# The per-layer record of sizes and semaphores in a two-layer MoE and attention kernel, moved from a namespace built in a loop to a named class

A Trainium2 kernel in raw Bass, reviewed for correctness before it was run.

## The reference

~~~python
import numpy as np
import jax
import jax.numpy as jnp
def _softmax(x, axis=-1):
    return jax.nn.softmax(x, axis=axis)
def _gelu(x):
    return jax.nn.gelu(x, approximate=True)
def _silu(x):
    return jax.nn.silu(x)
def _sigmoid(x):
    return jax.nn.sigmoid(x)
def _layernorm(x, axis=-1, eps=1e-05):
    m = jnp.mean(x, axis=axis, keepdims=True)
    v = jnp.var(x, axis=axis, keepdims=True)
    return (x - m) / jnp.sqrt(v + eps)
def _scatter_add(tgt, idx, src, axis=0):
    return tgt.at[idx].add(src)
def _segment_sum(src, seg, n):
    return jax.ops.segment_sum(src, seg, n)
kernel_name = 'mk_conv_attn_hybrid_d2_conv_nhwc768_r4_fec9df'
def setup_inputs(seed: int=0):
    np.random.seed(seed)
    _w = jnp.asarray
    def _rec_inputs():
        import jax
        import jax.numpy as jnp
        _gk = jax.random.key(seed)
        x = -0.0004039 + 1 * jax.random.normal(jax.random.fold_in(_gk, 1), (4, 16, 16, 192), jnp.float32)
        return x
    x = _rec_inputs()
    def _L0_conv_setup():
        import jax, jax.numpy as jnp
        import numpy as np
        N_EXPERTS = 8
        TOP_K = 2
        HIDDEN = 192
        INTER = 512
        def _gelu(h):
            return jax.nn.gelu(h, approximate=False)
        key = jax.random.key(seed)
        ks = jax.random.split(key, 12)
        s_in = 1.0 / np.sqrt(HIDDEN)
        s_mid = 1.0 / np.sqrt(INTER)
        return {'x': jax.random.normal(ks[0], (4, 16, 16, HIDDEN), dtype=jnp.float32), 'gate_w': jax.random.normal(ks[1], (N_EXPERTS, HIDDEN), dtype=jnp.float32), 'fc1_w': jax.random.uniform(ks[2], (N_EXPERTS, INTER, HIDDEN), jnp.float32, -s_in, s_in), 'fc1_b': jax.random.uniform(ks[3], (N_EXPERTS, INTER), jnp.float32, -s_in, s_in), 'fc2_w': jax.random.uniform(ks[4], (N_EXPERTS, HIDDEN, INTER), jnp.float32, -s_mid, s_mid), 'fc2_b': jax.random.uniform(ks[5], (N_EXPERTS, HIDDEN), jnp.float32, -s_mid, s_mid), 'w1_w': jax.random.uniform(ks[6], (INTER, HIDDEN), jnp.float32, -s_in, s_in), 'w1_b': jax.random.uniform(ks[7], (INTER,), jnp.float32, -s_in, s_in), 'w3_w': jax.random.uniform(ks[8], (INTER, HIDDEN), jnp.float32, -s_in, s_in), 'w3_b': jax.random.uniform(ks[9], (INTER,), jnp.float32, -s_in, s_in), 'w2_w': jax.random.uniform(ks[10], (HIDDEN, INTER), jnp.float32, -s_mid, s_mid), 'w2_b': jax.random.uniform(ks[11], (HIDDEN,), jnp.float32, -s_mid, s_mid)}
    _L0_conv_all = _L0_conv_setup()
    _L0_conv_in = {k: v for k, v in _L0_conv_all.items() if k in ('gate_w', 'fc1_w', 'fc1_b', 'fc2_w', 'fc2_b', 'w1_w', 'w1_b', 'w3_w', 'w3_b', 'w2_w', 'w2_b')}
    del _L0_conv_all
    def _L1_attn_setup():
        import jax, jax.numpy as jnp
        import numpy as np
        HIDDEN = 192
        HEADS = 12
        HEAD_DIM = HIDDEN // HEADS
        SCALE = HEAD_DIM ** (-0.5)
        GAMMA = 0.5
        def _spa_mask(N: int, dtype) -> jnp.ndarray:
            NUM = N // 4
            rows = jnp.arange(N) % NUM
            cols = jnp.arange(N) % NUM
            return jnp.where(rows[:, None] == cols[None, :], jnp.asarray(GAMMA, dtype), jnp.asarray(1.0, dtype))
        key = jax.random.key(seed)
        k1, k2, k3, k4 = jax.random.split(key, 4)
        B, N, C = (2, 512, HIDDEN)
        x = jax.random.normal(k1, (B, N, C), dtype=jnp.float32)
        w_qkv = jax.random.normal(k2, (3 * C, C), dtype=jnp.float32) * 0.02
        w_out = jax.random.normal(k3, (C, C), dtype=jnp.float32) * 0.02
        b_out = jax.random.normal(k4, (C,), dtype=jnp.float32) * 0.02
        return {'x': x, 'w_qkv': w_qkv, 'w_out': w_out, 'b_out': b_out}
    _L1_attn_all = _L1_attn_setup()
    _L1_attn_in = {k: v for k, v in _L1_attn_all.items() if k in ('w_qkv', 'w_out', 'b_out')}
    del _L1_attn_all
    def _L1_ffn_setup():
        import jax, jax.numpy as jnp
        import numpy as np
        E = 16
        TOP_K = 2
        C = 192
        I = 384
        B, T = (8, 512)
        def _expert(x, wg_e, wu_e, wd_e):
            return jax.nn.silu(x @ wg_e) * (x @ wu_e) @ wd_e
        key = jax.random.key(seed)
        ks = jax.random.split(key, 9)
        s = 0.02
        return {'x': jax.random.normal(ks[0], (B, T, C), jnp.float32), 'w_gate': jax.random.normal(ks[1], (C, E), jnp.float32) * s, 'expert_bias': jnp.zeros((E,), jnp.float32), 'wg': jax.random.normal(ks[2], (E, C, I), jnp.float32) * s, 'wu': jax.random.normal(ks[3], (E, C, I), jnp.float32) * s, 'wd': jax.random.normal(ks[4], (E, I, C), jnp.float32) * s, 'swg': jax.random.normal(ks[5], (C, I), jnp.float32) * s, 'swu': jax.random.normal(ks[6], (C, I), jnp.float32) * s, 'swd': jax.random.normal(ks[7], (I, C), jnp.float32) * s}
    _L1_ffn_all = _L1_ffn_setup()
    _L1_ffn_in = {k: v for k, v in _L1_ffn_all.items() if k in ('w_gate', 'expert_bias', 'wg', 'wu', 'wd', 'swg', 'swu', 'swd')}
    del _L1_ffn_all
    return {'x': x, 'L0_conv_gate_w': _L0_conv_in['gate_w'], 'L0_conv_fc1_w': _L0_conv_in['fc1_w'], 'L0_conv_fc1_b': _L0_conv_in['fc1_b'], 'L0_conv_fc2_w': _L0_conv_in['fc2_w'], 'L0_conv_fc2_b': _L0_conv_in['fc2_b'], 'L0_conv_w1_w': _L0_conv_in['w1_w'], 'L0_conv_w1_b': _L0_conv_in['w1_b'], 'L0_conv_w3_w': _L0_conv_in['w3_w'], 'L0_conv_w3_b': _L0_conv_in['w3_b'], 'L0_conv_w2_w': _L0_conv_in['w2_w'], 'L0_conv_w2_b': _L0_conv_in['w2_b'], 'L1_attn_w_qkv': _L1_attn_in['w_qkv'], 'L1_attn_w_out': _L1_attn_in['w_out'], 'L1_attn_b_out': _L1_attn_in['b_out'], 'L1_ffn_w_gate': _L1_ffn_in['w_gate'], 'L1_ffn_expert_bias': _L1_ffn_in['expert_bias'], 'L1_ffn_wg': _L1_ffn_in['wg'], 'L1_ffn_wu': _L1_ffn_in['wu'], 'L1_ffn_wd': _L1_ffn_in['wd'], 'L1_ffn_swg': _L1_ffn_in['swg'], 'L1_ffn_swu': _L1_ffn_in['swu'], 'L1_ffn_swd': _L1_ffn_in['swd']}
def reference(x, L0_conv_gate_w, L0_conv_fc1_w, L0_conv_fc1_b, L0_conv_fc2_w, L0_conv_fc2_b, L0_conv_w1_w, L0_conv_w1_b, L0_conv_w3_w, L0_conv_w3_b, L0_conv_w2_w, L0_conv_w2_b, L1_attn_w_qkv, L1_attn_w_out, L1_attn_b_out, L1_ffn_w_gate, L1_ffn_expert_bias, L1_ffn_wg, L1_ffn_wu, L1_ffn_wd, L1_ffn_swg, L1_ffn_swu, L1_ffn_swd):
    import jax
    import jax.numpy as jnp
    def _L0_conv_ref(x, gate_w, fc1_w, fc1_b, fc2_w, fc2_b, w1_w, w1_b, w3_w, w3_b, w2_w, w2_b):
        import jax, jax.numpy as jnp
        import numpy as np
        N_EXPERTS = 8
        TOP_K = 2
        HIDDEN = 192
        INTER = 512
        def _gelu(h):
            return jax.nn.gelu(h, approximate=False)
        B, H, W, C = x.shape
        xf = x.reshape(-1, C)
        scores = jax.nn.softmax(xf @ gate_w.T, axis=-1)
        top_v, top_i = jax.lax.top_k(scores, TOP_K)
        top_v = top_v / jnp.sum(top_v, axis=-1, keepdims=True)
        out = jnp.zeros_like(xf)
        for e in range(N_EXPERTS):
            w_e = jnp.sum(jnp.where(top_i == e, top_v, 0.0), axis=-1)
            h = _gelu(xf @ fc1_w[e].T + fc1_b[e])
            y = h @ fc2_w[e].T + fc2_b[e]
            out = out + w_e[:, None] * y
        shared = _gelu(xf @ w1_w.T + w1_b) * (xf @ w3_w.T + w3_b) @ w2_w.T + w2_b
        return (out + shared).reshape(B, H, W, C)
    def _L1_attn_ref(x, w_qkv, w_out, b_out):
        import jax, jax.numpy as jnp
        import numpy as np
        HIDDEN = 192
        HEADS = 12
        HEAD_DIM = HIDDEN // HEADS
        SCALE = HEAD_DIM ** (-0.5)
        GAMMA = 0.5
        def _spa_mask(N: int, dtype) -> jnp.ndarray:
            NUM = N // 4
            rows = jnp.arange(N) % NUM
            cols = jnp.arange(N) % NUM
            return jnp.where(rows[:, None] == cols[None, :], jnp.asarray(GAMMA, dtype), jnp.asarray(1.0, dtype))
        B, N, C = x.shape
        H, D = (HEADS, HEAD_DIM)
        qkv = jnp.einsum('bnc,fc->bnf', x, w_qkv).reshape(B, N, 3, H, D)
        qkv = jnp.transpose(qkv, (2, 0, 3, 1, 4))
        q, k, v = (qkv[0], qkv[1], qkv[2])
        att = jax.nn.softmax(jnp.einsum('bhxd,bhyd->bhxy', q, k) * SCALE, axis=-1)
        mask = _spa_mask(N, att.dtype)
        att = jax.nn.softmax(att * mask, axis=-1)
        out = jnp.einsum('bhxy,bhyd->bhxd', att, v)
        out = jnp.transpose(out, (0, 2, 1, 3)).reshape(B, N, C)
        return jnp.einsum('bnc,oc->bno', out, w_out) + b_out
    def _L1_ffn_ref(x, w_gate, expert_bias, wg, wu, wd, swg, swu, swd):
        import jax, jax.numpy as jnp
        import numpy as np
        E = 16
        TOP_K = 2
        C = 192
        I = 384
        B, T = (8, 512)
        def _expert(x, wg_e, wu_e, wd_e):
            return jax.nn.silu(x @ wg_e) * (x @ wu_e) @ wd_e
        Bq, Tq, Cq = x.shape
        xf = x.reshape(-1, Cq)
        n_tok = xf.shape[0]
        shared = _expert(xf, swg, swu, swd)
        logits = xf @ w_gate + expert_bias
        probs = jax.nn.softmax(logits, axis=-1)
        topk_p, topk_i = jax.lax.top_k(probs, TOP_K)
        topk_p = topk_p / jnp.sum(topk_p, axis=-1, keepdims=True)
        comb = jnp.zeros((n_tok, E), xf.dtype).at[jnp.arange(n_tok)[:, None], topk_i].add(topk_p)
        routed = jnp.zeros_like(xf)
        for e in range(E):
            routed = routed + comb[:, e:e + 1] * _expert(xf, wg[e], wu[e], wd[e])
        return (shared + routed).reshape(Bq, Tq, Cq)
    def _gn(v, G=32, eps=1e-05):
        B_, H_, W_, C_ = v.shape
        g = v.reshape(B_, H_, W_, G, C_ // G)
        m = jnp.mean(g, axis=(1, 2, 4), keepdims=True)
        s = jnp.var(g, axis=(1, 2, 4), keepdims=True)
        return ((g - m) / jnp.sqrt(s + eps)).reshape(v.shape)
    def _ln_c(v, eps=1e-06):
        m = jnp.mean(v, axis=-1, keepdims=True)
        s = jnp.var(v, axis=-1, keepdims=True)
        return (v - m) / jnp.sqrt(s + eps)
    def _ln_t(v, eps=1e-05):
        m = jnp.mean(v, axis=-1, keepdims=True)
        s = jnp.var(v, axis=-1, keepdims=True)
        return (v - m) / jnp.sqrt(s + eps)
    def _to_tokens(v):
        B_, H_, W_, C_ = v.shape
        return v.reshape(B_, H_ * W_, C_)
    def _from_tokens(t, like):
        return t.reshape(like.shape)
    x = x + _L0_conv_ref(_gn(x), L0_conv_gate_w, L0_conv_fc1_w, L0_conv_fc1_b, L0_conv_fc2_w, L0_conv_fc2_b, L0_conv_w1_w, L0_conv_w1_b, L0_conv_w3_w, L0_conv_w3_b, L0_conv_w2_w, L0_conv_w2_b)
    t = _to_tokens(x)
    t = t + _L1_attn_ref(_ln_t(t), L1_attn_w_qkv, L1_attn_w_out, L1_attn_b_out)
    t = t + _L1_ffn_ref(_ln_t(t), L1_ffn_w_gate, L1_ffn_expert_bias, L1_ffn_wg, L1_ffn_wu, L1_ffn_wd, L1_ffn_swg, L1_ffn_swu, L1_ffn_swd)
    x = _from_tokens(t, x)
    return x
_drawn_inputs = setup_inputs
def setup_inputs(seed=0):
    import zlib
    import numpy as np
    out = dict(_drawn_inputs(seed))
    spreads = {'L1_ffn_expert_bias': (0.0, 0.8)}
    factors = {'L0_conv_fc1_b': 4.116,
     'L0_conv_w1_b': 6.713,
     'L0_conv_w3_b': 7.079,
     'L1_attn_w_qkv': 8.0,
     'L1_attn_w_out': 8.0,
     'L1_attn_b_out': 3.058,
     'L1_ffn_w_gate': 5.79,
     'L1_ffn_wg': 5.342,
     'L1_ffn_wu': 5.277,
     'L1_ffn_wd': 5.288,
     'L1_ffn_swg': 3.77,
     'L1_ffn_swu': 3.752,
     'L1_ffn_swd': 3.759}
    for name, (base, spread) in spreads.items():
        noise = np.random.default_rng([zlib.crc32(name.encode()), seed]).standard_normal(out[name].shape)
        drawn = base * np.exp(spread * noise) if base else spread * noise
        out[name] = jnp.asarray(drawn.astype(out[name].dtype))
    for name, factor in factors.items():
        out[name] = (out[name] * factor).astype(out[name].dtype)
    return out
~~~

## The kernel before

This version passed the check below.

Parts that the change does not touch are left out, as marked.

~~~python
from contextlib import ExitStack
from types import SimpleNamespace
import numpy as np
import concourse.bass as bass
from concourse import mybir
ALU = mybir.AluOpType
ACT = mybir.ActivationFunctionType
AXX = mybir.AxisListType.X
F32 = mybir.dt.float32
I32 = mybir.dt.int32
U32 = mybir.dt.uint32
P = 128
IMAGES, TOKENS_IMG = 4, 256
T = IMAGES * TOKENS_IMG
NT = T // P
C = 192
CH = 96
NCH = C // CH
GROUP = C // 32
HEADS, D = 12, 16
DV = D + 1
ROWG = 32
QKC = 2 * HEADS * ROWG // P
TOPK = 2
E0, I0 = 8, 512
E1, I1 = 16, 384
NB0 = TOPK * T // P + E0 - 1
NB1 = TOPK * T // P + E1 - 1
OUT_OF_BOUNDS = 4096
C_IDENT = 0
C_TRI = C_IDENT + P
C_IOTA = C_TRI + P
C_GAVG = C_IOTA + P
C_MASK = C_GAVG + CH
C_TOK1 = C_MASK + TOKENS_IMG
C_BLK = C_TOK1 + NT
C_SUBT = C_BLK + NB1 + 1
C_ALL = C_SUBT + NT * E1
def constants():
    c = np.zeros((P, C_ALL), np.float32)
    n = np.arange(P)
    c[:, C_IDENT:C_IDENT + P] = np.eye(P)
    c[:, C_TRI:C_TRI + P] = n[:, None] < n[None, :]
    c[:, C_IOTA:C_IOTA + P] = n[None, :]
    g = np.arange(CH) // GROUP
    c[:CH, C_GAVG:C_GAVG + CH] = (g[:, None] == g[None, :]) / GROUP
    k = np.arange(TOKENS_IMG)
    c[:, C_MASK:C_MASK + TOKENS_IMG] = np.where(n[:, None] % 64 == k[None, :] % 64, 0.5, 1.0)
    c[:, C_TOK1:C_TOK1 + NT] = P * np.arange(NT)[None, :] + n[:, None] + 1
    c[:, C_BLK:C_BLK + NB1 + 1] = P * np.arange(NB1 + 1)[None, :]
    e = np.arange(E1)
    c[:E1, C_SUBT:C_SUBT + NT * E1] = np.tile(e[:, None] < e[None, :], (1, NT))
    return c
def build(nc, d, out):
    with ExitStack() as ctx:
        def sb(name, shape, dt=F32):
            return ctx.enter_context(nc.sbuf_tensor(name, shape, dt))
        def sem(name):
            return ctx.enter_context(nc.semaphore(name))
        bank = ctx.enter_context(nc.psum_tensor("bank", [P, 8, 512], F32))
        xn_rows = [nc.dram_tensor(f"xn_rows{l}", [T, C], F32).ap() for l in range(2)]
        sum0 = nc.dram_tensor("sum0", [T, C], F32).ap()
        def by_tile(ap):
            return ap.rearrange("(j p) c -> p j c", p=P)
        const = sb("const", [P, C_ALL])
        ident = const[:, C_IDENT:C_IDENT + P]
        tri = const[:, C_TRI:C_TRI + P]
        iota = const[:, C_IOTA:C_IOTA + P]
        gavg = const[0:CH, C_GAVG:C_GAVG + CH]
        mask = const[:, C_MASK:C_MASK + TOKENS_IMG]
        tok1 = const[:, C_TOK1:C_TOK1 + NT]
        blk_start = const[:, C_BLK:C_BLK + NB1 + 1]
        ones = sb("ones", [P, P])
        w_first = sb("w_first", [P, E1 * NCH * 2 * I1])
        w_second = sb("w_second", [P, E1 * (I1 // P) * C])
        wg_up = w_first[0:CH, :].rearrange("p (e k g i) -> p e k g i", e=E1, k=NCH, g=2)
        fc1 = w_first[0:CH + 1, 0:E0 * NCH * I0].rearrange("p (e k i) -> p e k i", e=E0, k=NCH)
        fc2 = w_second[:, 0:E0 * (I0 // P) * C]
        o = E0 * NCH * I0
        w13 = w_first[0:CH, o:o + NCH * 2 * I0].rearrange("p (k g i) -> p k g i", k=NCH, g=2)
        o += NCH * 2 * I0
        w2 = w_first[:, o:o + (I0 // P) * C].rearrange("p (i c) -> p i c", c=C)
        o += (I0 // P) * C
        hid0 = w_first[:, o:o + (I0 // P) * T].rearrange("p (i t) -> p i t", t=T)
        o += (I0 // P) * T
        x_t = w_first[0:CH, o:o + NCH * T].rearrange("p (k t) -> p k t", t=T)
        o += NCH * T
        a_end = E1 * NCH * 2 * I1
        a = a_end - (NCH * QKC * P + NCH * C)
        wqk = w_first[0:CH, a:a + NCH * QKC * P].rearrange("p (k c m) -> p k c m", k=NCH, c=QKC)
        wv = w_first[0:CH, a + NCH * QKC * P:a_end].rearrange("p (k c) -> p k c", k=NCH)
        a -= NCH * TOKENS_IMG
        o_t = w_first[0:CH + 1, a:a + NCH * TOKENS_IMG].rearrange("p (k t) -> p k t", k=NCH)
        a -= 2 * C
        o_tok = w_first[:, a:a + 2 * C].rearrange("p (q c) -> p q c", q=2)
        a -= NT * HEADS * DV
        v_tok = w_first[:, a:a + NT * HEADS * DV].rearrange("p (j h d) -> p j h d", j=NT, h=HEADS)
        assert o <= a
        a -= QKC * T
        qk_t = w_first[:, a:a + QKC * T].rearrange("p (c t) -> p c t", c=QKC)
        per_expert = NCH * 2 * I1
        EARLY = a // per_expert
        LATE = E1 - 2
        hid1 = w_first[:, LATE * per_expert:].rearrange("p (i t) -> p i t", t=T)
        comb_t = w_second[0:E0 + 1, E0 * (I0 // P) * C:E0 * (I0 // P) * C + T]
        scratch = sb("scratch", [P, 4096])
        def scratch_at(o, *dims):
            n = int(np.prod(dims))
            ap = scratch[:, o:o + n]
            return ap.rearrange("p (a b) -> p a b", a=dims[0]) if len(dims) == 2 else ap.rearrange(
                "p (a b c) -> p a b c", a=dims[0], b=dims[1])
        x_tok = sb("x_tok", [P, NT, C])
        xn_tok = sb("xn_tok", [P, NT, C])
        xn_t = sb("xn_t", [CH + 1, NCH, T])
        chan_stats = sb("chan_stats", [CH, NCH * IMAGES, 6])
        chan_mv = sb("chan_mv", [CH, NCH * IMAGES, 2])
        grp_mean = sb("grp_mean", [CH, NCH * IMAGES])
        chan_dev = sb("chan_dev", [CH, NCH * IMAGES])
        grp_rstd = sb("grp_rstd", [CH, NCH * IMAGES])
        tok_stats = sb("tok_stats", [P, NT, 6])
        tok_mv = sb("tok_mv", [P, NT, 2])
        tok_rstd = sb("tok_rstd", [P, NT])
        gate_w = [sb("gate0", [CH, NCH, E0]), sb("gate1", [CH + 1, NCH, E1])]
        b13 = sb("b13", [P, 2, I0 // P])
        b2 = sb("b2", [E0 + 1, C])
        wo = sb("wo", [CH + 1, NCH, C])
        sh1 = sb("sh1", [CH, NCH, 2, I1])
        sh1d = sb("sh1d", [P, I1 // P, C])
        logit = sb("logit", [P, NT, E1])
        top8 = sb("top8", [P, NT, 8])
        top8i = sb("top8i", [P, NT, 8], U32)
        choice = sb("choice", [P, NT, TOPK])
        gap = sb("gap", [P, NT])
        gap_e = sb("gap_e", [P, NT])
        gap_1 = sb("gap_1", [P, NT])
        weight = sb("weight", [P, TOPK, NT])
        picked = sb("picked", [P, TOPK, NT, E1])
        comb = sb("comb", [P, NT, E0 + 1])
        comb_a = sb("comb_a", [P, NT, E0])
        before = sb("before", [P, NT + 1, E1])
        count_i = sb("count_i", [E1, 1], I32)
        count_i2 = sb("count_i2", [E1, 1], I32)
        padded = sb("padded", [E1, 1])
        padded_b = sb("padded_b", [E1, P])
        ended = sb("ended", [E1, NB1 + 1])
        blk_expert = sb("blk_expert", [1, NB1 + 1], I32)
        at_pick = sb("at_pick", [P, NT, E1])
        slot = sb("slot", [P, TOPK, NT])
        slot_i = sb("slot_i", [P, TOPK * NT], I32)
        slot_j = sb("slot_j", [P, 2, TOPK * NT], I32)
        slot_f = sb("slot_f", [P, 2, TOPK * NT])
        at_place = scratch_at(0, TOPK * NT, P)
        in_blk = scratch_at(TOPK * NT * P, TOPK * NT, 2, NB1 + 1)
        eq_blk = scratch_at(TOPK * NT * (P + 2 * NB1 + 2), TOPK * NT, NB1 + 1)
        empty = sb("empty", [P, NB1 + 1])
        slot_tok = sb("slot_tok", [P, NB1 + 1], I32)
        slot_w = sb("slot_w", [P, NB1 + 1])
        rows = [sb(f"rows{i}", [P, C]) for i in range(2)]
        rows_t = sb("rows_t", [CH + 1, NCH, P])
        act_h = sb("act_h", [P, I0])
        act_g = sb("act_g", [P, I1])
        hid_t = sb("hid_t", [P, I0])
        y = [sb(f"y{i}", [P, C]) for i in range(2)]
        g_sh = [sb(f"g_sh{i}", [P, 512]) for i in range(2)]
        y_sh = [sb(f"y_sh{i}", [P, C]) for i in range(2)]
        neg_max = sb("neg_max", [P, 4, 2])
        exp_sum = sb("exp_sum", [P, 4, 2])
        exp_inv = sb("exp_inv", [P, 2, 2])
        e1 = [scratch_at(512 * i, 2, TOKENS_IMG) for i in range(3)]
        att = [scratch_at(512 * (3 + i), 2, TOKENS_IMG) for i in range(2)]
        p2_t = [scratch_at(512 * (5 + i), 2, TOKENS_IMG) for i in range(3)]
        o_inv = sb("o_inv", [P, 2, HEADS])
        s_const, s_x, s_gate0, s_sh0, s_fc1, s_fc2 = (sem(n) for n in (
            "const_loaded", "x_loaded", "gate0_loaded", "shared0_loaded", "fc1_loaded", "fc2_loaded"))
        s_attw, s_gate1, s_sh1, s_w1a, s_w1b = (sem(n) for n in (
            "attn_w_loaded", "gate1_loaded", "shared1_loaded", "gate_up_loaded", "down_loaded"))
        filled = sem("fills_done")
        x_tok_in = sem("x_tok_loaded")
        act_c, dve_c, pool_c = sem("act_own"), sem("dve_own"), sem("pool_own")
        chan_ready, dev_ready = sem("chan_stats_ready"), sem("chan_dev_ready")
        gmean_ps, gvar_ps = sem("group_mean_in_psum"), sem("group_var_in_psum")
        var_ready, std_ready = sem("var_ready"), sem("std_ready")
        xn_t_ready = sem("xn_t_ready")
        tp_ps = sem("norm_transposed_in_psum")
        tp_out = sem("norm_transposes_copied")
        xn_stored = sem("xn_rows_stored")
        xn_tok_ready = sem("xn_tok_ready")
        sum_ready = sem("sum0_loaded")
        layers = []
        for l, (E, NB, I) in enumerate(((E0, NB0, I0), (E1, NB1, I1))):
            names = ("logits_ps", "gap_ready", "gap_exp", "prefix_ready", "count_ps", "pads_ready",
                      "rank_ps", "ended_ready", "expert_ps", "expert_ready", "in_blk_ready",
                      "at_place_ready", "slots_ps", "slots_ready", "comb_ready", "comb_ps", "comb_out",
                      "sh_a_ps", "sh_c_ps", "sh_g_ready", "sh_h_ready", "sh_y_ps", "sh_y_ready",
                      "rows_t_ps", "rows_t_ready",
                      "first_ps", "up_ps", "gate_act", "hid_ready", "hid_t_ps", "hid_t_ready",
                      "y_ps", "y_ready", "added")
            layers.append(SimpleNamespace(
                l=l, E=E, NB=NB, I=I, IC=I // P, hid=(hid0, hid1)[l],
                sh_stored=[sem(f"L{l}_sh_stored{i}") for i in range(2)],
                rows_in=[sem(f"L{l}_rows_in{i}") for i in range(2)],
                **{n: sem(f"L{l}_{n}") for n in names}))
        L0, L1 = layers
        qk_ps, qk_out, v_ps, v_out = sem("qk_in_psum"), sem("qk_copied"), sem("v_in_psum"), sem("v_copied")
        qk_out_v = sem("qk_copied_by_vector")
        sc_ps, nmax_ready, e1_ready, att_ready = (
            sem("scores_in_psum"), sem("neg_max_ready"), sem("exp_ready"), sem("att_ready"))
        att_t_ps, p2_ready, av_ps = sem("att_t_in_psum"), sem("p2_ready"), sem("av_in_psum")
        o_ready, o_t_ps, o_t_ready, proj_ps, x_new = (
            sem("o_ready"), sem("o_t_in_psum"), sem("o_t_ready"), sem("proj_in_psum"), sem("x_updated"))
        out_done = sem("out_stored")
        def chained(eng, s):
            n = [0]
            def step(ins):
                n[0] += 1
                ins.then_inc(s, 1)
            def join():
                eng.wait_ge(s, n[0])
            def go(ins):
                step(ins)
                join()
            return step, join, go
        N_HEADS = IMAGES * HEADS
        ATT_STEPS = N_HEADS + 8
        OUT_T_LAG = 5
        HALF = T // 2
        plan = {
            0: (["logits", 0, 1, "count", 2, "rank", 3, "expert", 4, 5, "slots", 6, 7],
                ["top2", 0, 1, "pads", 2, "ended", 3, "expert", "place", 4, 5, "slots", 6, 7]),
            1: (["logits", 0, 1, "count", 2, "rank", 3, "expert", 4, "slots", 5],
                ["top2", 0, 1, "pads", 2, "ended", 3, "expert", "place", 4, "slots", 5]),
        }
        def bc(ap, axis, shape):
            return ap.unsqueeze(axis).to_broadcast(shape)
        block = ctx.enter_context(nc.Block())
        @block.sync
        def _(sp):
            sp.dma_start(x_t, d["x_t"]).then_inc(s_x, 16)
            sp.dma_start(const[:], d["const"]).then_inc(s_const, 16)
            sp.dma_start(gate_w[0][:], d["gate0"]).then_inc(s_gate0, 16)
            sp.dma_start(w13, d["w13"]).then_inc(s_sh0, 16)
            sp.dma_start(b13[:], d["b13"]).then_inc(s_sh0, 16)
            sp.dma_start(w2, d["w2"]).then_inc(s_sh0, 16)
            sp.dma_start(b2[0:E0, :], d["fc2_b"]).then_inc(s_sh0, 16)
            sp.dma_start(b2[E0:E0 + 1, :], d["w2_b"]).then_inc(s_sh0, 16)
            sp.dma_start(x_tok[:], by_tile(d["x"])).then_inc(x_tok_in, 16)
            sp.dma_start(fc1[0:CH], d["fc1"]).then_inc(s_fc1, 16)
            sp.dma_start(fc1[CH:CH + 1, :, 1, :], d["fc1_b"]).then_inc(s_fc1, 16)
            sp.dma_start(fc2, d["fc2"]).then_inc(s_fc2, 16)
            sp.wait_ge(tp_out, NT // 2)
            sp.dma_start(by_tile(xn_rows[0]), xn_tok[:]).then_inc(xn_stored, 16)
            sp.dma_start(wqk, d["wqk"]).then_inc(s_attw, 16)
            sp.dma_start(wv, d["wv"]).then_inc(s_attw, 16)
            sp.dma_start(wo[0:CH], d["wo"]).then_inc(s_attw, 16)
            sp.dma_start(wo[CH:CH + 1, 1, :], d["b_out"]).then_inc(s_attw, 16)
            sp.dma_start(gate_w[1][0:CH], d["gate1"]).then_inc(s_gate1, 16)
            sp.dma_start(gate_w[1][CH:CH + 1, 1, :], d["bias1"]).then_inc(s_gate1, 16)
            sp.dma_start(sh1[:], d["sh1"]).then_inc(s_sh1, 16)
            sp.dma_start(sh1d[:], d["sh1d"]).then_inc(s_sh1, 16)
            for j in range(NT):
                sp.wait_ge(L0.sh_y_ready, j + 1)
                sp.dma_start(sum0[j * P:(j + 1) * P], y_sh[j % 2][:]).then_inc(L0.sh_stored[j % 2], 16)
            sp.wait_ge(L0.added, 16 * NB0)
            sp.dma_start(x_tok[:], by_tile(sum0)).then_inc(sum_ready, 16)
            sp.wait_ge(L0.y_ps, NB0)
            for e in range(EARLY):
                sp.dma_start(wg_up[:, e], d["gate_up"][:, e]).then_inc(s_w1a, 16)
            sp.dma_start(w_second[:], d["down"]).then_inc(s_w1b, 16)
            sp.wait_ge(xn_tok_ready, 2 * NT)
            sp.dma_start(by_tile(xn_rows[1]), xn_tok[:]).then_inc(xn_stored, 16)
            for e in range(EARLY, LATE):
                sp.dma_start(wg_up[:, e], d["gate_up"][:, e]).then_inc(s_w1a, 16)
            for j in range(NT):
                sp.wait_ge(L1.sh_y_ready, j + 1)
                sp.dma_start(out[j * P:(j + 1) * P], y_sh[j % 2][:]).then_inc(L1.sh_stored[j % 2], 16)
            for e in range(LATE, E1):
                sp.dma_start(wg_up[:, e], d["gate_up"][:, e]).then_inc(s_w1a, 16)
            sp.wait_ge(L1.added, 16 * NB1)
        def pool_blocks(pool, L, target):
            pool.wait_ge(L.slots_ready, 1)
            pool.wait_ge(xn_stored, 16 * (L.l + 1))
            def gather(b):
                pool.indirect_dma_start(
                    rows[b % 2][:], None, xn_rows[L.l],
                    bass.IndirectOffsetOnAxis(slot_tok[:, b:b + 1].bitcast(U32), 0),
                    bounds_check=T - 1, oob_is_err=False).then_inc(L.rows_in[b % 2], 16)
            def add(b):
                pool.wait_ge(L.y_ready, b + 1)
                if b:
                    pool.wait_ge(L.added, b * 16)
                pool.indirect_dma_start(
                    target, bass.IndirectOffsetOnAxis(slot_tok[:, b:b + 1].bitcast(U32), 0), y[b % 2][:], None,
                    bounds_check=T - 1, oob_is_err=False, compute_op=ALU.add).then_inc(L.added, 16)
            AHEAD = 4
            for b in range(AHEAD):
                if b >= 2:
                    pool.wait_ge(L.rows_t_ps, b - 1)
                gather(b)
            for s in L.sh_stored:
                pool.wait_ge(s, 16 * NT // 2)
            for b in range(L.NB):
                add(b)
                if b + AHEAD <= L.NB:
                    pool.wait_ge(L.rows_t_ps, b + AHEAD - 1)
                    gather(b + AHEAD)
        @block.gpsimd
# ... lines 307 to 328 left out
        def act_shared(act, L, s):
            ic = s % L.IC
            act.wait_ge(L.sh_a_ps, s + 1)
            if s >= 2:
                act.wait_ge(L.sh_h_ready, s - 1)
            if L.l == 0:
                ins = nc.scalar.activation(g_sh[s % 2][:], bank[:, 4 + s % 2, :], ACT.Gelu,
                                           bias=b13[:, 0, ic:ic + 1])
            else:
                ins = nc.scalar.activation(g_sh[s % 2][:], bank[:, 4 + s % 2, :], ACT.Silu)
            ins.then_inc(L.sh_g_ready, 1)
        def act_rows(act, L, b):
            act.wait_ge(L.rows_t_ps, b + 1)
            nc.scalar.copy(rows_t[0:CH], bank[0:CH, 0, 0:NCH * P].rearrange("p (k t) -> p k t", k=NCH)
                           ).then_inc(L.rows_t_ready, 1)
        def act_block(act, L, b):
            act.wait_ge(L.first_ps, b + 1)
            if L.l == 0:
                nc.scalar.activation(act_h[:], bank[:, 5, :], ACT.Gelu).then_inc(L.hid_ready, 1)
            else:
                if not isinstance(b, int) or b > 0:
                    act.wait_ge(L.hid_ready, b)
                nc.scalar.activation(act_g[:], bank[:, 5, 0:I1], ACT.Silu).then_inc(L.gate_act, 1)
        def act_blocks(act, L):
            act_rows(act, L, 0)
            act_block(act, L, 0)
            act_rows(act, L, 1)
            with act.Fori(0, (L.NB - 1) // 2) as i:
                for u in range(2):
                    b = i * 2 + (u + 1)
# ... lines 359 to 361 left out
        def _(act):
            act.wait_ge(var_ready, 1)
            nc.scalar.sqrt(grp_rstd[:], grp_rstd[:]).then_inc(std_ready, 1)
            act_norm_transposes(act, 0)
            act.wait_ge(L0.gap_ready, 1)
            nc.scalar.activation(gap_e[:], gap[:], ACT.Exp).then_inc(L0.gap_exp, 1)
            for s in range(2 * L0.IC):
                act_shared(act, L0, s)
            act_blocks(act, L0)
# ... lines 371 to 405 left out
            act_norm_transposes(act, 2)
            act.wait_ge(L1.gap_ready, 1)
            nc.scalar.activation(gap_e[:], gap[:], ACT.Exp).then_inc(L1.gap_exp, 1)
            for s in range(2 * L1.IC):
                act_shared(act, L1, s)
            act_blocks(act, L1)
        @block.vector
        def _(dve):
# ... lines 414 to 439 left out
            def route(L, stage):
                E, NBP = L.E, L.NB + 1
                if stage == "top2":
                    dve.wait_ge(L.logits_ps, 1)
                    lg = logit[:, :, 0:E]
                    go(v.tensor_copy(lg, bank[:, 3, 0:NT * E].rearrange("p (j e) -> p j e", e=E)))
# ... lines 446 to 448 left out
                    for j in range(NT):
                        step(v.max_index(top8i[:, j, :], top8[:, j, :], logit[:, j, 0:E]))
                    v.tensor_tensor(gap[:], top8[:, :, 1], top8[:, :, 0], ALU.subtract).then_inc(L.gap_ready, 1)
                    join()
                    go(v.tensor_copy(choice[:], top8i[:, :, 0:TOPK]))
# ... lines 454 to 460 left out
                    for j in range(NT):
                        ins = v.tensor_tensor(before[:, j + 1, 0:E], before[:, j, 0:E], at_pick[:, j, 0:E], ALU.add)
                        if j < NT - 1:
                            go(ins)
                    ins.then_inc(L.prefix_ready, 1)
                    dve.wait_ge(L.gap_exp, 1)
                    go(v.tensor_scalar(gap_1[:], gap_e[:], 1.0, None, ALU.add))
                    go(v.reciprocal(weight[:, 0, :], gap_1[:]))
                    go(v.tensor_tensor(weight[:, 1, :], gap_e[:], weight[:, 0, :], ALU.mult))
                    if L.l == 0:
# ... lines 471 to 473 left out
                        v.tensor_tensor(comb[:, :, 0:E], comb[:, :, 0:E], comb_a[:], ALU.add
                                        ).then_inc(L.comb_ready, 1)
                elif stage == "pads":
                    dve.wait_ge(L.count_ps, 1)
                    go(v.tensor_scalar(count_i[0:E], bank[0:E, 3, 256:257], float(P - 1), None, ALU.add))
                    go(v.tensor_scalar(count_i2[0:E], count_i[0:E], 7, 7, ALU.arith_shift_right,
                                       ALU.arith_shift_left))
                    go(v.tensor_copy(padded[0:E], count_i2[0:E]))
                    v.tensor_scalar(padded_b[0:E], ones[0:E, :], padded[0:E, 0:1], None, ALU.mult
                                    ).then_inc(L.pads_ready, 1)
                elif stage == "ended":
                    dve.wait_ge(L.rank_ps, 1)
                    go(v.tensor_copy(padded[0:E], bank[0:E, 3, 260:261]))
                    v.tensor_scalar(ended[0:E, 0:NBP], blk_start[0:E, 0:NBP], padded[0:E, 0:1], None,
                                    ALU.is_ge).then_inc(L.ended_ready, 1)
                    rank = bank[:, 7, 0:NT * E].rearrange("p (j e) -> p j e", e=E)
                    for k in range(TOPK):
# ... lines 491 to 497 left out
                elif stage == "expert":
                    dve.wait_ge(L.expert_ps, 1)
                    v.tensor_scalar(blk_expert[:, 0:NBP], bank[0:1, 3, 264:264 + NBP], float(E - 1), None,
                                    ALU.min).then_inc(L.expert_ready, 1)
                elif stage == "place":
                    n = TOPK * NT
                    go(v.tensor_tensor(eq_blk[:, :, 0:NBP], bc(iota[:, 0:NBP], 1, [P, n, NBP]),
                                       bc(slot_f[:, 1, :], 2, [P, n, NBP]), ALU.is_equal))
                    for k in range(TOPK):
                        s = slice(k * NT, (k + 1) * NT)
                        v.tensor_tensor(in_blk[:, s, 0, 0:NBP], eq_blk[:, s, 0:NBP],
                                        bc(tok1, 2, [P, NT, NBP]), ALU.mult).then_inc(L.in_blk_ready, 1)
                        v.tensor_tensor(in_blk[:, s, 1, 0:NBP], eq_blk[:, s, 0:NBP],
                                        bc(weight[:, k, :], 2, [P, NT, NBP]), ALU.mult
                                        ).then_inc(L.in_blk_ready, 1)
                    for m in range(n):
                        v.tensor_scalar(at_place[:, m, :], iota, slot_f[:, 0, m:m + 1], None, ALU.is_equal
                                        ).then_inc(L.at_place_ready, 1)
                elif stage == "slots":
                    dve.wait_ge(L.slots_ps, 1)
                    sm = bank[:, 6, 0:2 * NBP].rearrange("p (w b) -> p w b", w=2)
                    go(v.tensor_scalar(empty[:, 0:NBP], sm[:, 0], 0.0, float(OUT_OF_BOUNDS), ALU.is_equal, ALU.mult))
# ... lines 520 to 522 left out
                    join()
                    dve.sem_inc(L.slots_ready, 1)
            def shared(L, s):
                half, ic = s // L.IC, s % L.IC
                dve.wait_ge(L.sh_c_ps, s + 1)
                dve.wait_ge(L.sh_g_ready, s + 1)
                dst = L.hid[:, ic, half * HALF:(half + 1) * HALF]
                if L.l == 0:
                    ins = v.scalar_tensor_tensor(dst, bank[:, 1 + s % 2, :], b13[:, 1, ic:ic + 1],
                                                 g_sh[s % 2][:], ALU.add, ALU.mult)
                else:
                    ins = v.tensor_tensor(dst, bank[:, 1 + s % 2, :], g_sh[s % 2][:], ALU.mult)
                ins.then_inc(L.sh_h_ready, 1)
            def shared_out(L):
                if L.l == 0:
                    for half in range(2):
                        dve.wait_ge(L.comb_ps, half + 1)
                        v.tensor_copy(comb_t[:, half * HALF:(half + 1) * HALF], bank[0:E0 + 1, 1 + half, :]
                                      ).then_inc(L.comb_out, 1)
                    dve.wait_ge(x_tok_in, 16)
                for j in range(NT):
                    dve.wait_ge(L.sh_y_ps, j + 1)
                    if j >= 2:
                        dve.wait_ge(L.sh_stored[j % 2], 16 * (j // 2))
                    v.tensor_tensor(y_sh[j % 2][:], bank[:, 4 + j % 2, 0:C], x_tok[:, j, :], ALU.add
                                    ).then_inc(L.sh_y_ready, 1)
            def hid_copy(L, b):
                dve.wait_ge(L.hid_t_ps, b + 1)
                v.tensor_copy(hid_t[:, 0:L.I], bank[:, 7, 0:L.I]).then_inc(L.hid_t_ready, 1)
            def product(L, b):
                dve.wait_ge(L.up_ps, b + 1)
                dve.wait_ge(L.gate_act, b + 1)
                v.tensor_tensor(act_h[:, 0:I1], bank[:, 6, 0:I1], act_g[:], ALU.mult).then_inc(L.hid_ready, 1)
            def result(L, b, u, first=False):
                dve.wait_ge(L.y_ps, b + 1)
                if not first:
                    dve.wait_ge(L.added, (b - 1) * 16)
                v.tensor_scalar(y[u][:], bank[:, 1, 0:C], slot_w[:, bass.ds(b, 1)], None, ALU.mult
                                ).then_inc(L.y_ready, 1)
            def blocks(L):
                if L.l:
                    product(L, 0)
# ... lines 565 to 571 left out
                result(L, 1, 1, True)
                with dve.Fori(0, (L.NB - 3) // 2) as i:
                    for u in range(2):
                        b = i * 2 + (u + 3)
# ... lines 576 to 578 left out
                        result(L, b - 1, u)
                hid_copy(L, L.NB - 1)
                result(L, L.NB - 1, (L.NB - 1) % 2)
            def layernorm(which):
                for j in range(NT):
# ... lines 584 to 596 left out
            shared_out(L0)
            blocks(L0)
            dve.wait_ge(sum_ready, 16)
            layernorm(1)
# ... lines 601 to 652 left out
            shared_out(L1)
            blocks(L1)
        @block.tensor
        def _(pe):
            def tile(j):
                return slice(j * P, (j + 1) * P)
            def route(L, stage):
                E, NBP = L.E, L.NB + 1
                if stage == "logits":
                    pe.wait_ge(s_gate0 if L.l == 0 else s_gate1, 16 if L.l == 0 else 32)
                    rows_k = CH + 1 if L.l else CH
                    for j in range(NT):
                        for k in range(NCH):
                            kr = rows_k if k == 1 else CH
                            ins = pe.matmul(bank[:, 3, j * E:(j + 1) * E], xn_t[0:kr, k, tile(j)],
                                            gate_w[L.l][0:kr, k, :], start=(k == 0), stop=(k == NCH - 1))
                    ins.then_inc(L.logits_ps, 1)
                elif stage == "count":
                    pe.wait_ge(L.prefix_ready, 1)
                    pe.matmul(bank[0:E, 3, 256:257], before[:, NT, 0:E], ones[:, 0:1],
                              start=True, stop=True).then_inc(L.count_ps, 1)
                elif stage == "rank":
                    pe.wait_ge(L.pads_ready, 1)
                    dst = bank[:, 7, 0:NT * E].rearrange("p (j e) -> p j e", e=E)
                    subt = const[0:E, C_SUBT:C_SUBT + NT * E1].rearrange("p (j e) -> p j e", e=E1)[:, :, 0:E]
# ... lines 678 to 681 left out
                    pe.matmul(bank[0:E, 3, 260:261], ident[0:E, 0:E], padded[0:E, :], start=False, stop=True
                              ).then_inc(L.rank_ps, 1)
                elif stage == "expert":
                    pe.wait_ge(L.ended_ready, 1)
                    pe.matmul(bank[0:1, 3, 264:264 + NBP], ones[0:E, 0:1], ended[0:E, 0:NBP],
                              start=True, stop=True).then_inc(L.expert_ps, 1)
                elif stage == "slots":
                    n = TOPK * NT
                    pe.wait_ge(L.in_blk_ready, 2 * TOPK)
                    pe.wait_ge(L.at_place_ready, n)
                    dst = bank[:, 6, 0:2 * NBP].rearrange("p (w b) -> p w b", w=2)
                    for m in range(n):
                        ins = pe.matmul(dst, at_place[:, m, :], in_blk[:, m, :, 0:NBP],
                                        start=(m == 0), stop=(m == n - 1))
                    ins.then_inc(L.slots_ps, 1)
            def shared(L, s):
                half, ic = s // L.IC, s % L.IC
                w = w13 if L.l == 0 else sh1
                for g, (bk, done) in enumerate(((4, L.sh_a_ps), (1, L.sh_c_ps))):
                    if s >= 2:
                        pe.wait_ge(L.sh_g_ready if g == 0 else L.sh_h_ready, s - 1)
                    for k in range(NCH):
                        ins = pe.matmul(bank[:, bk + s % 2, :], w[:, k, g, ic * P:(ic + 1) * P],
# ... lines 705 to 707 left out
            def shared_out(L):
                steps = 2 * L.IC
                if L.l == 0:
                    pe.wait_ge(L.comb_ready, 1)
                    pe.wait_ge(L.sh_h_ready, steps)
                    for half in range(2):
                        for j in range(NT // 2):
                            ins = pe.transpose(bank[0:E0 + 1, 1 + half, tile(j)],
                                               comb[:, half * NT // 2 + j, :], ident)
                        ins.then_inc(L.comb_ps, 1)
                pe.wait_ge(L.sh_h_ready, steps)
                w = w2 if L.l == 0 else sh1d[:]
                for j in range(NT):
                    if j >= 2:
                        pe.wait_ge(L.sh_y_ready, j - 1)
                    dst = bank[:, 4 + j % 2, 0:C]
                    for ic in range(L.IC):
                        ins = pe.matmul(dst, L.hid[:, ic, tile(j)], w[:, ic, :], start=(ic == 0),
                                        stop=(L.l == 1 and ic == L.IC - 1))
                    if L.l == 0:
                        pe.wait_ge(L.comb_out, 1 if j < NT // 2 else 2)
                        ins = pe.matmul(dst, comb_t[:, tile(j)], b2[:], start=False, stop=True)
                    ins.then_inc(L.sh_y_ps, 1)
            def rows_transpose(L, b, u, n):
                pe.wait_ge(L.rows_in[u], (n + 1) * 16)
                for k in range(NCH):
                    ins = pe.transpose(bank[0:CH, 0, tile(k)], rows[u][:, k * CH:(k + 1) * CH], ident)
                ins.then_inc(L.rows_t_ps, 1)
            def expert_of(L, b):
                return pe.value_load(blk_expert[0:1, bass.ds(b, 1)], min_val=0, max_val=L.E - 1)
            def first(L, b):
                e = expert_of(L, b)
                pe.wait_ge(L.rows_t_ready, b + 1)
                if L.l == 0:
                    for k in range(NCH):
                        kr = CH + k
                        ins = pe.matmul(bank[:, 5, :], rows_t[0:kr, k, :],
                                        w_first[0:kr, bass.ds(e * (NCH * I0) + k * I0, I0)],
                                        start=(k == 0), stop=(k == NCH - 1))
                    ins.then_inc(L.first_ps, 1)
                else:
                    for g, done in enumerate((L.first_ps, L.up_ps)):
                        for k in range(NCH):
                            ins = pe.matmul(bank[:, 5 + g, 0:I1], rows_t[0:CH, k, :],
# ... lines 752 to 754 left out
            def hid_transpose(L, b):
                pe.wait_ge(L.hid_ready, b + 1)
                for ic in range(L.IC):
                    ins = pe.transpose(bank[:, 7, tile(ic)], act_h[:, tile(ic)], ident)
                ins.then_inc(L.hid_t_ps, 1)
            def second(L, b, first_block=False):
                e = expert_of(L, b)
                pe.wait_ge(L.hid_t_ready, b + 1)
                if not first_block:
                    pe.wait_ge(L.y_ready, b)
                for ic in range(L.IC):
                    ins = pe.matmul(bank[:, 1, 0:C], hid_t[:, tile(ic)],
                                    w_second[:, bass.ds(e * (L.IC * C) + ic * C, C)],
                                    start=(ic == 0), stop=(ic == L.IC - 1))
                ins.then_inc(L.y_ps, 1)
            def blocks(L):
                pe.wait_ge(L.expert_ready, 1)
                pe.wait_ge(L.sh_y_ready, NT)
                rows_transpose(L, 0, 0, 0)
                if L.l == 0:
# ... lines 775 to 788 left out
                second(L, 1)
                with pe.Fori(0, (L.NB - 3) // 2) as i:
                    for u in range(2):
                        b = i * 2 + (u + 3)
# ... lines 793 to 795 left out
                        second(L, b - 1)
                hid_transpose(L, L.NB - 1)
                second(L, L.NB - 1)
            pe.wait_ge(s_const, 16)
            pe.wait_ge(chan_ready, NCH * IMAGES)
# ... lines 801 to 815 left out
            def moe_before(L):
# ... lines 817 to 821 left out
                shared_out(L)
                blocks(L)
            moe_before(L0)
            def norm_transposes(which):
# ... lines 826 to 914 left out
_OUT = ((4, 16, 16, C), "float32")
def kernel(**inputs):
    import concourse.bacc as bacc
    from concourse.bass_utils import run_bass_kernel_spmd
    a = {k: np.asarray(v) for k, v in inputs.items()}
    def chunks(w):
# ... lines 921 to 953 left out
    d = {k: nc.dram_tensor(f"in_{k}", v.shape, mybir.dt.from_np(v.dtype), kind="ExternalInput").ap()
         for k, v in arrays.items()}
    out = nc.dram_tensor("out_0", (T, C), F32, kind="ExternalOutput").ap()
# ... lines 957 to 960 left out
~~~

## The change

The change replaces the `SimpleNamespace` built from a tuple of strings with a class `Layer` whose constructor sets every size and creates every semaphore by name. Each semaphore thus becomes an explicit attribute that a reader can search for. `build` constructs two layers with `Layer(l, E, NB, I, (hid0, hid1)[l], sem)`, and the engine programs keep using `L0` and `L1` as before.

~~~diff
--- before.py
+++ after.py
@@ -1,6 +1,5 @@
 from contextlib import ExitStack
-from types import SimpleNamespace
 import numpy as np
 import concourse.bass as bass
 from concourse import mybir
 ALU = mybir.AluOpType
@@ -50,8 +49,47 @@
     c[:, C_BLK:C_BLK + NB1 + 1] = P * np.arange(NB1 + 1)[None, :]
     e = np.arange(E1)
     c[:E1, C_SUBT:C_SUBT + NT * E1] = np.tile(e[:, None] < e[None, :], (1, NT))
     return c
+class Layer:
+    def __init__(self, n, experts, blocks, inner, hid, sem):
+        self.l, self.E, self.NB, self.I, self.IC, self.hid = n, experts, blocks, inner, inner // P, hid
+        self.sh_stored = [sem(f"L{n}_sh_stored{i}") for i in range(2)]
+        self.rows_in = [sem(f"L{n}_rows_in{i}") for i in range(2)]
+        self.logits_ps = sem(f"L{n}_logits_ps")
+        self.gap_ready = sem(f"L{n}_gap_ready")
+        self.gap_exp = sem(f"L{n}_gap_exp")
+        self.prefix_ready = sem(f"L{n}_prefix_ready")
+        self.count_ps = sem(f"L{n}_count_ps")
+        self.pads_ready = sem(f"L{n}_pads_ready")
+        self.rank_ps = sem(f"L{n}_rank_ps")
+        self.ended_ready = sem(f"L{n}_ended_ready")
+        self.expert_ps = sem(f"L{n}_expert_ps")
+        self.expert_ready = sem(f"L{n}_expert_ready")
+        self.in_blk_ready = sem(f"L{n}_in_blk_ready")
+        self.at_place_ready = sem(f"L{n}_at_place_ready")
+        self.slots_ps = sem(f"L{n}_slots_ps")
+        self.slots_ready = sem(f"L{n}_slots_ready")
+        self.comb_ready = sem(f"L{n}_comb_ready")
+        self.comb_ps = sem(f"L{n}_comb_ps")
+        self.comb_out = sem(f"L{n}_comb_out")
+        self.sh_a_ps = sem(f"L{n}_sh_a_ps")
+        self.sh_c_ps = sem(f"L{n}_sh_c_ps")
+        self.sh_g_ready = sem(f"L{n}_sh_g_ready")
+        self.sh_h_ready = sem(f"L{n}_sh_h_ready")
+        self.sh_y_ps = sem(f"L{n}_sh_y_ps")
+        self.sh_y_ready = sem(f"L{n}_sh_y_ready")
+        self.rows_t_ps = sem(f"L{n}_rows_t_ps")
+        self.rows_t_ready = sem(f"L{n}_rows_t_ready")
+        self.first_ps = sem(f"L{n}_first_ps")
+        self.up_ps = sem(f"L{n}_up_ps")
+        self.gate_act = sem(f"L{n}_gate_act")
+        self.hid_ready = sem(f"L{n}_hid_ready")
+        self.hid_t_ps = sem(f"L{n}_hid_t_ps")
+        self.hid_t_ready = sem(f"L{n}_hid_t_ready")
+        self.y_ps = sem(f"L{n}_y_ps")
+        self.y_ready = sem(f"L{n}_y_ready")
+        self.added = sem(f"L{n}_added")
 def build(nc, d, out):
     with ExitStack() as ctx:
         def sb(name, shape, dt=F32):
             return ctx.enter_context(nc.sbuf_tensor(name, shape, dt))
@@ -187,20 +225,9 @@
         xn_tok_ready = sem("xn_tok_ready")
         sum_ready = sem("sum0_loaded")
         layers = []
         for l, (E, NB, I) in enumerate(((E0, NB0, I0), (E1, NB1, I1))):
-            names = ("logits_ps", "gap_ready", "gap_exp", "prefix_ready", "count_ps", "pads_ready",
-                      "rank_ps", "ended_ready", "expert_ps", "expert_ready", "in_blk_ready",
-                      "at_place_ready", "slots_ps", "slots_ready", "comb_ready", "comb_ps", "comb_out",
-                      "sh_a_ps", "sh_c_ps", "sh_g_ready", "sh_h_ready", "sh_y_ps", "sh_y_ready",
-                      "rows_t_ps", "rows_t_ready",
-                      "first_ps", "up_ps", "gate_act", "hid_ready", "hid_t_ps", "hid_t_ready",
-                      "y_ps", "y_ready", "added")
-            layers.append(SimpleNamespace(
-                l=l, E=E, NB=NB, I=I, IC=I // P, hid=(hid0, hid1)[l],
-                sh_stored=[sem(f"L{l}_sh_stored{i}") for i in range(2)],
-                rows_in=[sem(f"L{l}_rows_in{i}") for i in range(2)],
-                **{n: sem(f"L{l}_{n}") for n in names}))
+            layers.append(Layer(l, E, NB, I, (hid0, hid1)[l], sem))
         L0, L1 = layers
         qk_ps, qk_out, v_ps, v_out = sem("qk_in_psum"), sem("qk_copied"), sem("v_in_psum"), sem("v_copied")
         qk_out_v = sem("qk_copied_by_vector")
         sc_ps, nmax_ready, e1_ready, att_ready = (
~~~

## The check

The check is the build for the chip, then a run in the instruction-level simulator with its race detector on. The run must end, and the outputs must be finite and agree with the reference within bounds. The ways it can end:

A. it passes
B. a data race: two accesses to the same memory (SBUF, PSUM or DRAM) that nothing orders, a PSUM bank conflict among them
C. a semaphore race: a wait that different increments can meet, or an increment or clear that is not ordered with a wait and can change what the wait sees
D. deadlock or hang: instructions wait on each other for ever, whether the build finds the cycle, the simulator stops, or the run times out
E. NaN or inf turns up in an output or on the way
F. wrong values: finite, but they differ from the reference by more than the check allows
G. a read of memory that was never written or still holds another tile's data, or an access out of bounds
H. the build refuses the kernel: no space, an operand or instruction that the hardware rules do not allow, or a check of the builder such as low-precision accumulation
I. the chip stops the program with an error

## The review, before the run

The change touches only Python that runs while the program is built. No instruction, wait, access pattern or DMA line is edited. The question is whether `L0` and `L1` carry the same values, and whether the same semaphores are created.

**Sizes.** The call is `Layer(l, E, NB, I, (hid0, hid1)[l], sem)` and the signature is `(self, n, experts, blocks, inner, hid, sem)`.
- The tuple assignment has six targets and six values, in matching order: `l, E, NB, I, IC, hid`.
- `inner // P` uses the module's `P = 128`. This gives IC = 4 for I0 = 512 and IC = 3 for I1 = 384, as before.
- NB0 = 16 + 7 = 23 and NB1 = 16 + 15 = 31 reach `self.NB` unchanged.
- `hid0` has 4 × T columns. `hid1` has 2 × 1536 = 3072 = 3 × T columns. Each goes to the layer whose IC it fits.

**Attributes.** The old tuple had 34 names, and the constructor sets 34.
- They run in the same order: `logits_ps` to `comb_out` (17), `sh_a_ps` to `rows_t_ready` (8), `first_ps` to `added` (9).
- Pairs easily crossed were compared for attribute against string: `sh_a_ps`/`sh_c_ps`, `sh_g_ready`/`sh_h_ready`, `sh_y_ps`/`sh_y_ready`, `rows_t_ps`/`rows_t_ready`, `hid_t_ps`/`hid_t_ready`, `y_ps`/`y_ready`. Each attribute has its own string, so no two share a semaphore.
- `sh_stored` and `rows_in` are still lists of two. This suits `L.sh_stored[j % 2]`, `L.rows_in[b % 2]` and `for s in L.sh_stored`.

**Allocation.** The old keyword arguments were evaluated left to right: the two `sh_stored`, the two `rows_in`, then the names. The constructor keeps that order, so semaphores are allocated in the same sequence. With n = 0 and 1, `f"L{n}_..."` yields the same unique names. Each layer has 38 and the kernel 122 in all, below the 256 per core that the Trainium skill's overview states.

**Lifetime.** The `sem` passed in is still the closure that calls `ctx.enter_context(nc.semaphore(name))`. The semaphores therefore live until the same `ExitStack` closes, after the block.

**Counts over the loops.** These depend on NB and IC, so they were rechecked.
- VectorE peels its first blocks, then runs `dve.Fori(0, (L.NB - 3) // 2)`: 10 trips for layer 0 and 14 for layer 1. With b = 2i + u + 3, b covers 3 to 22 and 3 to 30.
- `result(L, b - 1, u)` covers 2 to NB − 2, and the tail does NB − 1. `y_ready` thus ends at NB, which matches `add(b)` waiting for `b + 1`.
- `added` rises by 16 per block, and SP waits for `16 * NB0` before it reloads `x_tok`.
- The shared stage makes 2 × IC = 8 and 6 increments of `sh_h_ready`, equal to `steps` in `shared_out`.
- `in_blk_ready` gets four increments against `2 * TOPK` = 4, and `at_place_ready` gets 16 against n = 16.

**Buffers and banks.** `y`, `rows`, `y_sh`, `g_sh` and the eight PSUM banks have the same writers, readers and waits as in the passing version. Numerics and initialisation are also the same.

**Names in scope.** `Layer` is defined at module level before `build` and is not rebound in the code shown. The parameter `blocks` shadows nothing inside the constructor, and the `blocks(L)` functions are local to the engine programs. The loop variables `l, E, NB, I` are still bound in `build` as before.

The place that deserves the least trust is the removed import. If an omitted region also used `SimpleNamespace`, a NameError would stop the build. The one visible use is the replaced one, and the omitted lines are in engine programs and host-side packing, where nothing suggests a second. An omitted read of a layer attribute is safe, because the attribute set is identical.

The emitted program should match the passing one instruction for instruction.

Chances: A 97%, B 0.5%, C 0.5%, D 0.4%, E 0.1%, F 0.4%, G 0.1%, H 0.9%, I 0.1%.

Forecast: A

## The result

The version passed the check.

## Which parts matter

Each of these was run through the same check:

- the change without its part at lines 2 to 2 (from `from types import SimpleNamespace`) of the kernel before: passed the check

## Why

The change alters how the record behind `L0` and `L1` is built and edits no engine program. For it to hold, both records must carry the same sizes and the same set of distinct semaphores.

**Positional arguments.** `Layer(l, E, NB, I, (hid0, hid1)[l], sem)` meets `(self, n, experts, blocks, inner, hid, sem)` in order. The six-way assignment sets `l, E, NB, I, IC, hid` from six matching values. The old call used keywords, so order could not hurt it; now it can. Swapping `blocks` and `inner` would give layer 0 an NB of 512 and an IC of 23 // 128 = 0 (not run).

**The hidden buffer.** `hid0` goes to layer 0 and `hid1` to layer 1.
- `hid0` starts at column 8192 + 2048 + 768 = 11008 of `w_first` and ends at 15104.
- One expert of layer 1 takes 1536 columns, so this span touches experts 7, 8 and 9. EARLY is 13984 // 1536 = 9, so experts 7 and 8 are in the early load.
- `hid1` lies over experts 14 and 15. SP loads these after its loop of waits on `L1.sh_y_ready`.
- With the two exchanged, layer 1's shared expert would write into the columns of the gate and up weights of experts 7 to 9, and layer 0 would index a fourth chunk of a three-chunk view (not run).

**Derived size.** `inner // P` gives 4 and 3. The wait `pe.wait_ge(L.sh_h_ready, steps)` counts `2 * L.IC`, while the shared steps are listed by hand in `plan`: 0 to 7 for layer 0 and 0 to 5 for layer 1. The lines that walk `plan` are left out. If they call `shared` once per number, a wrong IC would set the wait apart from the increments, besides spoiling the sums and the slices (not run).

**One semaphore per attribute.** All 34 names of the tuple return as attributes, and each calls `sem` once. Two attributes sharing one object, say `sh_a_ps` and `sh_c_ps`, would let ScalarE's `act.wait_ge(L.sh_a_ps, s + 1)` pass on the other product's increment (not run). Crossing only two label strings would be harmless, because the engines use the object and not its label (not run). A missing attribute would stop the build at its first use.

**Pairs and prefix.** `sh_stored` and `rows_in` remain lists of two, as `L.sh_stored[j % 2]` and `L.rows_in[b % 2]` need. The prefix `L{n}_` keeps the two layers' names apart.

**Lifetime and number.** The `sem` passed in still enters each semaphore into the `ExitStack` of `build`. The lines shown create 28 + 76 + 18 = 122. The Trainium skill's overview gives 256 per NeuronCore.

**The import.** `SimpleNamespace` was needed at the replaced call. The full version passed without the import, so nothing the check reached needs it. The run that kept the import and made the other edits also passed, so the removal neither helps nor harms.

The evidence does not settle whether the emitted program is identical to the old one, since no listing of the two was compared. No run isolates a single attribute or size, so those rest on the reading of the code.

## On a chip

No run on a chip is shown. The diff edits no line that issues an instruction, so what stays open was open before: for instance, `s_sh0` collects five transfers, and the Trainium skill's page on DMA says that when two transfers in flight share one semaphore, a wait for the count of the first can pass before its data has fully landed; the waits on it are in lines left out.

## The review in hindsight

The forecast was right. The deciding step was to treat the edit as a change of build-time Python and to compare the two records field by field: "The old tuple had 34 names, and the constructor sets 34", together with the match of call to signature.

It put the least trust in the removed import, which the printed lines could not close. The local name `names`, which the change also removes from `build`, left the same doubt and was not mentioned. The passing run closes both for all code the check reached.

One step is slightly looser than it reads. "`y_ready` thus ends at NB" needs a result for block 0, while the lines shown give block 1, blocks 2 to NB − 2 and block NB − 1. Block 0 must come from lines left out, which the change does not touch, so the conclusion stands. The comparison of attribute against string was also less important than it looks, because a crossed label alone would not change which object the engines wait on.

## What to carry to other kernels

When a record of semaphores and sizes is rebuilt in another form, check that the attribute set is the same, that each attribute gets its own object, that the semaphores live as long as before, and that list members stay lists. When keyword arguments become positional, match the call to the signature one by one, above all for buffer views that overlay other data. For a removed import or local name, look for every other use of the name.
